# Layer-norm statistics on the Vector engine: epsilon moved into the aggregation, smaller statistics buffers

A Trainium2 kernel in raw Bass, reviewed for correctness before it was run.

## The reference

~~~python
import numpy as np
import jax
import jax.numpy as jnp
def _softmax(x, axis=-1):
    return jax.nn.softmax(x, axis=axis)
def _gelu(x):
    return jax.nn.gelu(x, approximate=True)
def _silu(x):
    return jax.nn.silu(x)
def _sigmoid(x):
    return jax.nn.sigmoid(x)
def _layernorm(x, axis=-1, eps=1e-05):
    m = jnp.mean(x, axis=axis, keepdims=True)
    v = jnp.var(x, axis=axis, keepdims=True)
    return (x - m) / jnp.sqrt(v + eps)
def _scatter_add(tgt, idx, src, axis=0):
    return tgt.at[idx].add(src)
def _segment_sum(src, seg, n):
    return jax.ops.segment_sum(src, seg, n)
kernel_name = 'mk_audio_tower_d2_tok_audfeat1024_r4_19f706'
def setup_inputs(seed: int=0):
    np.random.seed(seed)
    _w = jnp.asarray
    def _rec_inputs():
        import jax
        import jax.numpy as jnp
        _rk = jax.random.key(seed)
        x = -0.000392918 + 0.999932 * jax.random.normal(jax.random.fold_in(_rk, 1), (64, 256, 32), jnp.float32)
        return x
    x = _rec_inputs()
    def _L0_tok_setup():
        import jax, jax.numpy as jnp
        import numpy as np
        PATCH_LEN = 16
        STRIDE = 16
        D_MODEL = 256
        N_CHANNELS = 32
        EPS = 1e-05
        key = jax.random.key(seed)
        k1, k2, k3 = jax.random.split(key, 3)
        B, L, C = (64, 2048, N_CHANNELS)
        in_dim = PATCH_LEN * C
        x = jax.random.normal(k1, (B, L, C), dtype=jnp.float32)
        lim = 1.0 / np.sqrt(in_dim)
        W = jax.random.uniform(k2, (D_MODEL, in_dim), minval=-lim, maxval=lim, dtype=jnp.float32)
        b = jax.random.uniform(k3, (D_MODEL,), minval=-lim, maxval=lim, dtype=jnp.float32)
        gamma = jnp.ones((D_MODEL,), dtype=jnp.float32)
        beta = jnp.zeros((D_MODEL,), dtype=jnp.float32)
        return {'x': x, 'W': W, 'b': b, 'gamma': gamma, 'beta': beta}
    _L0_tok_all = _L0_tok_setup()
    _L0_tok_in = {k: v for k, v in _L0_tok_all.items() if k in ('W', 'b', 'gamma', 'beta')}
    del _L0_tok_all
    def _L0_attn_setup():
        import jax, jax.numpy as jnp
        import numpy as np
        DIM = 256
        HEADS = 16
        DIM_HEAD = 64
        SOFTCAP = 50.0
        key = jax.random.key(seed)
        k1, k2, k3, k4 = jax.random.split(key, 4)
        b, n = (2, 512)
        dim_inner = HEADS * DIM_HEAD
        x = jax.random.normal(k1, (b, n, DIM), dtype=jnp.float32)
        w_qkv = jax.random.normal(k2, (DIM, 3 * dim_inner), dtype=jnp.float32) * 0.02
        w_gates = jax.random.normal(k3, (DIM, HEADS), dtype=jnp.float32) * 0.02
        w_out = jax.random.normal(k4, (dim_inner, DIM), dtype=jnp.float32) * 0.02
        return {'x': x, 'w_qkv': w_qkv, 'w_gates': w_gates, 'w_out': w_out}
    _L0_attn_all = _L0_attn_setup()
    _L0_attn_in = {k: v for k, v in _L0_attn_all.items() if k in ('w_qkv', 'w_gates', 'w_out')}
    del _L0_attn_all
    def _L0_ffn_setup():
        import jax, jax.numpy as jnp
        import numpy as np
        D_MODEL = 256
        key = jax.random.key(seed)
        k_x, k_w, k_a1, k_a2 = jax.random.split(key, 4)
        x = jax.random.normal(k_x, (4, 512, D_MODEL), dtype=jnp.float32)
        weight = jax.random.normal(k_w, (D_MODEL, D_MODEL), dtype=jnp.float32) * 0.02
        aux_weight1 = jax.random.normal(k_a1, (D_MODEL, D_MODEL), dtype=jnp.float32) * 0.02
        aux_weight2 = jax.random.normal(k_a2, (D_MODEL, D_MODEL), dtype=jnp.float32) * 0.02
        bias = jnp.zeros((D_MODEL,), dtype=jnp.float32)
        return {'x': x, 'weight': weight, 'aux_weight1': aux_weight1, 'aux_weight2': aux_weight2, 'bias': bias}
    _L0_ffn_all = _L0_ffn_setup()
    _L0_ffn_in = {k: v for k, v in _L0_ffn_all.items() if k in ('weight', 'aux_weight1', 'aux_weight2', 'bias')}
    del _L0_ffn_all
    def _L1_attn_setup():
        import jax, jax.numpy as jnp
        import numpy as np
        HEADS = 16
        def fenwick_mask(T):
            m = np.zeros((T, T), dtype=bool)
            for i in range(T):
                j = i + 1
                while j <= T:
                    m[i, j - 1] = True
                    j += j & -j
                step = 1
                while i - step >= 0:
                    m[i, i - step] = True
                    step *= 2
            m &= np.tril(np.ones((T, T), dtype=bool))
            return jnp.asarray(m)
        key = jax.random.key(seed)
        ks = jax.random.split(key, 4)
        B, T, C = (2, 512, 256)
        x = jax.random.normal(ks[0], (B, T, C), dtype=jnp.float32)
        W_qkv = jax.random.normal(ks[1], (C, 3 * C), dtype=jnp.float32) * C ** (-0.5)
        b_qkv = jnp.zeros((3 * C,), dtype=jnp.float32)
        W_proj = jax.random.normal(ks[2], (C, C), dtype=jnp.float32) * C ** (-0.5)
        b_proj = jnp.zeros((C,), dtype=jnp.float32)
        return {'x': x, 'W_qkv': W_qkv, 'b_qkv': b_qkv, 'W_proj': W_proj, 'b_proj': b_proj}
    _L1_attn_all = _L1_attn_setup()
    _L1_attn_in = {k: v for k, v in _L1_attn_all.items() if k in ('W_qkv', 'b_qkv', 'W_proj', 'b_proj')}
    del _L1_attn_all
    def _L1_ffn_setup():
        import jax, jax.numpy as jnp
        import numpy as np
        BLOCK = 16
        _GRID = jnp.array([0.0, 0.5, 1.0, 1.5, 2.0, 3.0, 4.0, 6.0], dtype=jnp.float32)
        _MID = jnp.array([0.25, 0.75, 1.25, 1.75, 2.5, 3.5, 5.0], dtype=jnp.float32)
        def fp4_quant_dequant(x):
            shape = x.shape
            xb = x.reshape(shape[:-1] + (shape[-1] // BLOCK, BLOCK))
            scale = jnp.max(jnp.abs(xb), axis=-1, keepdims=True) / 6.0
            scale = jnp.maximum(scale, jnp.float32(1e-12))
            xn = xb / scale
            idx = jnp.searchsorted(_MID, jnp.abs(xn))
            q = _GRID[idx] * jnp.sign(xn) * scale
            return q.reshape(shape)
        def fp4_linear(x, w):
            xq = fp4_quant_dequant(x)
            wq = fp4_quant_dequant(w)
            return jnp.einsum('bsk,nk->bsn', xq, wq)
        key = jax.random.key(seed)
        k1, k2, k3, k4 = jax.random.split(key, 4)
        H, I = (256, 704)
        x = jax.random.normal(k1, (4, 1024, H), dtype=jnp.float32)
        w_gate = jax.random.normal(k2, (I, H), dtype=jnp.float32) * 0.02
        w_up = jax.random.normal(k3, (I, H), dtype=jnp.float32) * 0.02
        w_down = jax.random.normal(k4, (H, I), dtype=jnp.float32) * 0.02
        return {'x': x, 'w_gate': w_gate, 'w_up': w_up, 'w_down': w_down}
    _L1_ffn_all = _L1_ffn_setup()
    _L1_ffn_in = {k: v for k, v in _L1_ffn_all.items() if k in ('w_gate', 'w_up', 'w_down')}
    del _L1_ffn_all
    return {'x': x, 'L0_tok_W': _L0_tok_in['W'], 'L0_tok_b': _L0_tok_in['b'], 'L0_tok_gamma': _L0_tok_in['gamma'], 'L0_tok_beta': _L0_tok_in['beta'], 'L0_attn_w_qkv': _L0_attn_in['w_qkv'], 'L0_attn_w_gates': _L0_attn_in['w_gates'], 'L0_attn_w_out': _L0_attn_in['w_out'], 'L0_ffn_weight': _L0_ffn_in['weight'], 'L0_ffn_aux_weight1': _L0_ffn_in['aux_weight1'], 'L0_ffn_aux_weight2': _L0_ffn_in['aux_weight2'], 'L0_ffn_bias': _L0_ffn_in['bias'], 'L1_attn_W_qkv': _L1_attn_in['W_qkv'], 'L1_attn_b_qkv': _L1_attn_in['b_qkv'], 'L1_attn_W_proj': _L1_attn_in['W_proj'], 'L1_attn_b_proj': _L1_attn_in['b_proj'], 'L1_ffn_w_gate': _L1_ffn_in['w_gate'], 'L1_ffn_w_up': _L1_ffn_in['w_up'], 'L1_ffn_w_down': _L1_ffn_in['w_down']}
def reference(x, L0_tok_W, L0_tok_b, L0_tok_gamma, L0_tok_beta, L0_attn_w_qkv, L0_attn_w_gates, L0_attn_w_out, L0_ffn_weight, L0_ffn_aux_weight1, L0_ffn_aux_weight2, L0_ffn_bias, L1_attn_W_qkv, L1_attn_b_qkv, L1_attn_W_proj, L1_attn_b_proj, L1_ffn_w_gate, L1_ffn_w_up, L1_ffn_w_down):
    import jax
    import jax.numpy as jnp
    def _L0_tok_ref(x, W, b, gamma, beta):
        import jax, jax.numpy as jnp
        import numpy as np
        PATCH_LEN = 16
        STRIDE = 16
        D_MODEL = 256
        N_CHANNELS = 32
        EPS = 1e-05
        B, L, C = x.shape
        n = (L - PATCH_LEN) // STRIDE + 1
        idx = jnp.arange(n)[:, None] * STRIDE + jnp.arange(PATCH_LEN)[None, :]
        patches = x[:, idx, :]
        patches = patches.reshape(B, n, PATCH_LEN * C)
        h = jnp.einsum('bnf,df->bnd', patches, W) + b
        mu = jnp.mean(h, axis=-1, keepdims=True)
        var = jnp.mean(jnp.square(h - mu), axis=-1, keepdims=True)
        out = (h - mu) * jax.lax.rsqrt(var + EPS) * gamma + beta
        return out
    def _L0_attn_ref(x, w_qkv, w_gates, w_out):
        import jax, jax.numpy as jnp
        import numpy as np
        DIM = 256
        HEADS = 16
        DIM_HEAD = 64
        SOFTCAP = 50.0
        b, n, _ = x.shape
        scale = DIM_HEAD ** (-0.5)
        qkv = jnp.einsum('bnf,fe->bne', x, w_qkv).reshape(b, n, 3, HEADS, DIM_HEAD)
        qkv = jnp.moveaxis(qkv, 2, 0)
        q, k, v = jnp.moveaxis(qkv, 3, 2)
        q = q * scale
        sim = jnp.einsum('bhid,bhjd->bhij', q, k)
        sim = SOFTCAP * jnp.tanh(sim / SOFTCAP)
        mask_value = -jnp.finfo(sim.dtype).max
        causal_mask = jnp.triu(jnp.ones((n, n), dtype=bool), 1)
        sim = jnp.where(causal_mask, mask_value, sim)
        attn = jax.nn.softmax(sim, axis=-1)
        out = jnp.einsum('bhij,bhjd->bhid', attn, v)
        gates = jax.nn.sigmoid(jnp.einsum('bnf,fh->bhn', x, w_gates))[..., None]
        out = out * gates
        out = jnp.transpose(out, (0, 2, 1, 3)).reshape(b, n, HEADS * DIM_HEAD)
        return jnp.einsum('bne,ef->bnf', out, w_out)
    def _L0_ffn_ref(x, weight, aux_weight1, aux_weight2, bias):
        import jax, jax.numpy as jnp
        import numpy as np
        D_MODEL = 256
        h = jnp.einsum('btc,cd->btd', x, weight)
        h = jnp.einsum('btc,cd->btd', h, aux_weight1)
        h = jnp.einsum('btc,cd->btd', h, aux_weight2)
        return jnp.tanh(h + bias)
    def _L1_attn_ref(x, W_qkv, b_qkv, W_proj, b_proj):
        import jax, jax.numpy as jnp
        import numpy as np
        HEADS = 16
        def fenwick_mask(T):
            m = np.zeros((T, T), dtype=bool)
            for i in range(T):
                j = i + 1
                while j <= T:
                    m[i, j - 1] = True
                    j += j & -j
                step = 1
                while i - step >= 0:
                    m[i, i - step] = True
                    step *= 2
            m &= np.tril(np.ones((T, T), dtype=bool))
            return jnp.asarray(m)
        B, T, C = x.shape
        H = HEADS
        Dh = C // H
        scale = Dh ** (-0.5)
        qkv = (x @ W_qkv + b_qkv).reshape(B, T, 3, H, Dh)
        qkv = jnp.transpose(qkv, (2, 0, 3, 1, 4))
        q, k, v = (qkv[0], qkv[1], qkv[2])
        attn = jnp.einsum('bhtd,bhsd->bhts', q, k) * scale
        mask = fenwick_mask(T)
        attn = jnp.where(mask[None, None], attn, -jnp.inf)
        attn = jax.nn.softmax(attn, axis=-1)
        out = jnp.einsum('bhts,bhsd->bhtd', attn, v)
        out = jnp.transpose(out, (0, 2, 1, 3)).reshape(B, T, C)
        return out @ W_proj + b_proj
    def _L1_ffn_ref(x, w_gate, w_up, w_down):
        import jax, jax.numpy as jnp
        import numpy as np
        BLOCK = 16
        _GRID = jnp.array([0.0, 0.5, 1.0, 1.5, 2.0, 3.0, 4.0, 6.0], dtype=jnp.float32)
        _MID = jnp.array([0.25, 0.75, 1.25, 1.75, 2.5, 3.5, 5.0], dtype=jnp.float32)
        def fp4_quant_dequant(x):
            shape = x.shape
            xb = x.reshape(shape[:-1] + (shape[-1] // BLOCK, BLOCK))
            scale = jnp.max(jnp.abs(xb), axis=-1, keepdims=True) / 6.0
            scale = jnp.maximum(scale, jnp.float32(1e-12))
            xn = xb / scale
            idx = jnp.searchsorted(_MID, jnp.abs(xn))
            q = _GRID[idx] * jnp.sign(xn) * scale
            return q.reshape(shape)
        def fp4_linear(x, w):
            xq = fp4_quant_dequant(x)
            wq = fp4_quant_dequant(w)
            return jnp.einsum('bsk,nk->bsn', xq, wq)
        gate = fp4_linear(x, w_gate)
        y = fp4_linear(x, w_up)
        h = jax.nn.silu(gate) * y
        return fp4_linear(h, w_down)
    h = _L0_tok_ref(x, L0_tok_W, L0_tok_b, L0_tok_gamma, L0_tok_beta)
    h = h + _L0_attn_ref(_layernorm(h, axis=-1), L0_attn_w_qkv, L0_attn_w_gates, L0_attn_w_out)
    h = h + _L0_ffn_ref(_layernorm(h, axis=-1), L0_ffn_weight, L0_ffn_aux_weight1, L0_ffn_aux_weight2, L0_ffn_bias)
    h = h + _L1_attn_ref(_layernorm(h, axis=-1), L1_attn_W_qkv, L1_attn_b_qkv, L1_attn_W_proj, L1_attn_b_proj)
    h = h + _L1_ffn_ref(_layernorm(h, axis=-1), L1_ffn_w_gate, L1_ffn_w_up, L1_ffn_w_down)
    return h
_drawn_inputs = setup_inputs
def setup_inputs(seed=0):
    import zlib
    import numpy as np
    out = dict(_drawn_inputs(seed))
    spreads = {'L0_tok_gamma': (1.0, 0.2),
     'L0_tok_beta': (0.0, 0.1),
     'L0_ffn_bias': (0.0, 0.1),
     'L1_attn_b_qkv': (0.0, 0.1),
     'L1_attn_b_proj': (0.0, 0.1)}
    factors = {'L0_attn_w_gates': 6.477}
    for name, (base, spread) in spreads.items():
        noise = np.random.default_rng([zlib.crc32(name.encode()), seed]).standard_normal(out[name].shape)
        drawn = base * np.exp(spread * noise) if base else spread * noise
        out[name] = jnp.asarray(drawn.astype(out[name].dtype))
    for name, factor in factors.items():
        out[name] = (out[name] * factor).astype(out[name].dtype)
    return out
~~~

## The kernel before

This version passed the check below.

Parts that the change does not touch are left out, as marked.

~~~python
import numpy as np
import concourse.bass as bass
from concourse import mybir
from contextlib import ExitStack
FP32 = mybir.dt.float32
FP32R = mybir.dt.float32r
BF16 = mybir.dt.bfloat16
U32 = mybir.dt.uint32
ALU = mybir.AluOpType
ACT = mybir.ActivationFunctionType
AX = mybir.AxisListType
P = 128
TOKENS, D = 1024, 256
PAIR = 2 * P
PASSES = TOKENS // PAIR
LAST = PASSES - 1
PATCH = 512
SEQ = 16
KC = D // P
H0, DH0 = 16, 64
INNER = H0 * DH0
SOFTCAP = 50.0
H1, DH1 = 16, 16
REACH = (0, 1, 2, 4, 8)
FF = 704
HALF = FF // 2
FC = -(-FF // P)
BLOCK = 16
EPS = 1e-5
MASKED = -3e38
CAPPED = -100.0
BELOW_ONE = float(np.float32(1 - 2.0 ** -24))
SLOTS = 3
QKVG = 3 * INNER + H0
V_COLS = [(2 * INNER, 6), (2 * INNER + 384, 6), (2 * INNER + 768, 4)]
PARTS = {"qkv0": (0, 512), "qkv1": (512, 1024), "qkv2": (1024, 1536), "qkv3": (1536, 2048),
         "qkv4": (2048, 2816), "qkv5": (2816, QKVG)}
ORDER = {e: order.split() for e, order in {
# ... lines 39 to 100 left out
def constants():
    tok, col = np.arange(P)[:, None], np.arange(P)[None, :]
    ident = (tok == col).astype(np.float32)
    key, query = tok % 32, np.arange(32)[None, :]
    causal = np.where((key // SEQ == query // SEQ) & (key <= query), 0.0, CAPPED)
    at, other = tok % 32, np.arange(32)[None, :]
    fenwick = np.where((at // SEQ == other // SEQ) & np.isin(at - other, REACH), 0.0, MASKED)
    parity = np.concatenate([tok // DH1 % 2 == e for e in range(2)], 1)
    pick = (tok % 32 == 0) & (tok < 64) & (col >= 0)
    return np.concatenate([ident, causal, fenwick, parity, pick], 1).astype(np.float32)
CONST_COLS = P + 32 + 32 + 2 + P
# ... lines 112 to 150 left out
class Steps:
    def __init__(self, eng, sem):
        self.eng, self.sem, self.n = eng, sem, 0
    def done(self, ins):
        ins.then_inc(self.sem, 1)
        self.n += 1
        return ins
    def wait(self):
        self.eng.wait_ge(self.sem, self.n)
def program(nc, x, tok_w, tok_b, tok_gamma, tok_beta, w_qkv, w_gates, w_out, ff_w, ff_a1, ff_a2,
            ff_b, w1_qkv, b1_qkv, w1_proj, b1_proj, w_gate, w_up, w_down, consts, out):
    ctx = ExitStack()
    with ctx:
        def sb(name, shape, dt=FP32):
            return ctx.enter_context(nc.sbuf_tensor(name, shape, dt))
        def sem(name):
            return ctx.enter_context(nc.semaphore(name))
        def floats(buffers):
            return sum(int(np.prod(s[1:])) for _, s, _ in buffers)
        def sharing(*lists):
            made = []
            for buffers in lists:
                with ExitStack() as scope:
                    made += [scope.enter_context(nc.sbuf_tensor(name, shape, dt)) for name, shape, dt in buffers]
# ... lines 175 to 190 left out
        fenwick_16 = sb("fenwick_16", [P, 32], BF16)
        minus_half = sb("minus_half", [P, 1])
        tokw_h = sb("tokw_hi", [P, PATCH // P, D], FP32R)
        tokw_l = sb("tokw_lo", [P, PATCH // P, D], FP32R)
# ... lines 195 to 211 left out
                made[b] = sb(b, shape, dt)
            for j in range(2):
                for a, c in ((hidden, quant),):
                    for b, t in zip([q[0] for q in a[j] + c[j]], sharing(a[j], c[j])):
                        made[b] = t
                for b, t in zip([q[0] for q in ff[j] + tanh[j] + turned[j]], sharing(ff[j], tanh[j], turned[j])):
                    made[b] = t
            return made
        with ExitStack() as under:
            wqkv_raw = under.enter_context(nc.sbuf_tensor("wqkv_raw", [P, KC, QKVG], FP32))
        last_lo = []
        outer = ctx
        with ExitStack() as ctx:
            made_b = second("b", lists("b"))
        ctx = outer
        wqkv_l = sb("wqkv_lo", [P, KC, QKVG], FP32R)
        with ExitStack() as ctx:
            bT_hi_b = sb("bT_hi_b", [P, KC, PAIR], FP32R)
            bT_lo_b = sb("bT_lo_b", [P, KC, PAIR], FP32R)
            v1_b = sb("v1_b", [P, 2, H1, DH1 + 1])
        ctx = outer
        wqkv_h = sb("wqkv_hi", [P, KC, QKVG], FP32R)
        w1_raw, w1_l = sharing([("w1_raw", [P, KC, 3 * D], FP32)], [("w1_lo", [P, KC, 3 * D], FP32R)])
        w1_h = sb("w1_hi", [P, KC, 3 * D], FP32R)
        wgu_h = sb("wgu_hi", [P, KC, 2, FF], FP32R)
        wgu_l = sb("wgu_lo", [P, KC, 2, FF], FP32R)
        ffw_raw, ffwT, wout_s = sharing([("ffw_raw", [P, 3, KC, D], FP32), ("ffwT", [P, KC, D], FP32)],
                                        [("wout_s", [P, INNER // P, D], FP32)])
        ffc = sb("ffc", [P, KC, D])
        wproj_s = sb("wproj_s", [P, KC, D])
        wdn = sb("wdn", [P, FC, D])
        x_in = sb("x_in", [P, 2, PATCH])
        xT_hi = sb("xT_hi", [P, PATCH // P, P], FP32R)
        xT_lo = sb("xT_lo", [P, PATCH // P, P], FP32R)
        res = sb("res", [P, SLOTS, 2, D])
        n0 = sb("n0", [P, 2, D])
        aT_hi = sb("aT_hi", [P, KC, PAIR], FP32R)
        aT_lo = sb("aT_lo", [P, KC, PAIR], FP32R)
        bias_raw, qkT = sharing([("bias_raw", [P, 5 * D], FP32)], [("qkT", [P, 2 * INNER // P, PAIR], FP32)])
        v_aug = sb("v_aug", [P, 2, H0, DH0 + 1])
        tanh_s = sb("tanh_s", [P, 2, H0 // 2, 32])
        tokw_raw, c1T, probs = sharing([("tokw_raw", [P, KC, PATCH], FP32)], [("c1T", [P, KC, D], FP32)],
                                       [("probs", [P, 2, 2, H0 // 2, 32], FP32)])
        gate_t = sb("gate_t", [P, 2, H0])
        rden = sb("rden", [P, H0])
        fac = sb("fac", [P, H0])
        o_sb = sb("o_sb", [P, INNER])
        oT = sb("oT", [P, INNER // P, P])
        v1_a = sb("v1_a", [P, 2, H1, DH1 + 1])
        qs = sb("qs", [P, 2, 2, 2, FF // BLOCK])
        ln_st = sb("ln_st", [P, 2, 5, 2, 6])
        ln_mv = sb("ln_mv", [P, 2, 5, 2, 2])
        ln_ve = sb("ln_ve", [P, 2, 5, 2])
        ln_rs = sb("ln_rs", [P, 2, 5, 2])
        with ExitStack() as raw_ctx:
            def raw(name, shape):
                return raw_ctx.enter_context(nc.sbuf_tensor(name, shape, FP32))
            wgu_raw = raw("wgu_raw", [P, 2, FC, D])
            wdn_raw = raw("wdn_raw", [P, KC, FF])
            wq_n = [raw(f"wq_n{k}", [P, FF]) for k in range(2)]
            wq_s = [raw(f"wq_s{k}", [P, 2, FF // BLOCK]) for k in range(2)]
            wq_m = raw("wq_m", [P, FF])
        made_a = second("a", lists("a"))
        bT_hi_a = sb("bT_hi_a", [P, KC, PAIR], FP32R)
        bT_lo_a = sb("bT_lo_a", [P, KC, PAIR], FP32R)
        def which(i):
            return int(i == LAST)
        def of(k, i, j=""):
            return (made_b if which(i) else made_a)[f"{k}{'b' if which(i) else 'a'}{j}"]
        bT_hi, bT_lo, v1 = (bT_hi_a, bT_hi_b), (bT_lo_a, bT_lo_b), (v1_a, v1_b)
        def p1T(i, j):
            return of("k1s", i, j)[:, :, :, :].rearrange("p b e t -> p (b e) t")
        def res_(i, j):
            return res[:, i % SLOTS, j, :]
        def kept(i):
            return i - 1 if i and which(i) == which(i - 1) else -1
        psum = ctx.enter_context(nc.psum_tensor("psum", [P, 8, 512], FP32))
        att = psum[:, 2:5, :]
        full = [sem(f"bank{b}_full") for b in range(8)]
        free = [sem(f"bank{b}_free") for b in range(8)]
        first_uses = {**{f"xT{j}": [f"xT{j}"] for j in range(2)}, **{f"tok{j}": [f"tok{j}"] for j in range(2)},
                      "aT": ["aT"], **{f"qk{m}": [f"qk{m}"] for m in range(8)},
                      **{f"v{j}{g}": [f"v{j}{g}"] for j in range(2) for g in range(3)},
                      **{f"s{j}": [f"s{j}0", f"s{j}1"] for j in range(2)},
                      **{f"oT{j}": [f"oT{j}0", f"oT{j}1"] for j in range(2)},
                      **{f"out{j}": [f"out{j}"] for j in range(2)}}
        second_uses = {f"{u}_{j}": [f"{u}_{j}"] for j in range(2)
                       for u in ("nT", "ffn", "bT", "sc1", "mx1", "o1T", "proj", "yT", "down")}
        for j in range(2):
            second_uses[f"qkv1_{j}"] = [f"qk1_{j}", f"val1_{j}"]
            second_uses.update({f"g{g}_{j}": [f"g{g}_{j}", f"u{g}_{j}"] for g in range(2)})
            second_uses[f"hT_{j}"] = [f"hT0_{j}", f"hT1_{j}"]
        prep_uses = {"turn_tok": ["tok_w0", "tok_w1"], "turn_ff": ["ffwT"], "join_ff1": ["c1T"], "join_ff2": ["ffc"],
                     **{f"turn_{w}{k}": [f"wgu{m}{k}{r}" for r in range(2)]
                        for m, w in enumerate(("gate", "up")) for k in range(KC)},
                     "turn_down": ["wdn0", "wdn1", "wdn2"]}
        def split_name(token):
            s, _, i = token.partition(".")
            return s, int(i or 0)
        def uses(table, wanted):
            return [(u, i) for s, i in map(split_name, ORDER["pe"]) if s in table and wanted(s, i) for u in table[s]]
        ring1 = Ring(psum, (0, 1), full, free, uses(first_uses, lambda s, i: True))
        early = Ring(psum, (5, 6, 7), full, free, uses({**prep_uses, **second_uses},
                                                       lambda s, i: s in prep_uses or not which(i)))
        late = Ring(psum, (2, 3, 4), full, free, uses(second_uses, lambda s, i: which(i)))
        prep = early
# ... lines 318 to 322 left out
        x_loaded = sem("x_loaded")
        filled = {k: sem("filled_" + k) for k in ("minus_half", "raw_rows", "ones", "ones_b", "tables")}
        DIRECT = [f"qkv{p}" for p in range(6)] + ["w1"]
        w_hi = {k: sem("high_" + k) for k in DIRECT}
# ... lines 327 to 338 left out
        LN = [f"{k}_{j}" for k in range(5) for j in range(2)]
# ... lines 340 to 377 left out
        def _(sp):
            def load_w(k, dst, src, **kw):
                sp.dma_start(dst, src, **kw).then_inc(ld[k], 16)
            def part(k):
                a, b = PARTS[k]
# ... lines 383 to 387 left out
                if i:
                    ring1.made(sp, i - 1, "xT0", "xT1")
                sp.dma_start(x_in[:, :, :], x_v[i]).then_inc(x_loaded, 16)
            def store(j):
                def stage(i):
                    ring2(i).read_out(sp, i, f"down_{j}")
                    sp.dma_start(out_v[i][:, j, :], res_(i, j)).then_inc(stored[j], 16)
                return stage
            load_w("consts", cst[:, :], consts)
            load_w("tokw", tokw_raw[:, :, :], tok_w.rearrange("(c p) f -> p c f", p=P))
            load(0)
            load_w("tokb", bias_raw[0:64, 0:D], tok_b.partition_broadcast(64))
            for n_, v in enumerate((tok_gamma, tok_beta, b1_proj)):
                load_w("rows", rows[:, n_, :], v.partition_broadcast(P))
            part("qkv3")
            part("qkv0")
            load_w("biases", bias_raw[0:64, D:2 * D], ff_b.partition_broadcast(64))
            load_w("biases", bias_raw[0:64, 2 * D:5 * D], b1_qkv.partition_broadcast(64))
            part("qkv2")
            part("qkv1")
            part("qkv4")
            part("qkv5")
            whole = FF // P
            for m, (k, v) in enumerate((("gate", w_gate), ("up", w_up))):
                load_w(k, wgu_raw[:, m, 0:whole, :], v[0:whole * P, :].rearrange("(c p) n -> p c n", p=P))
                load_w(k, wgu_raw[0:FF - whole * P, m, whole, :], v[whole * P:FF, :])
                if m == 0:
                    for n_, w in enumerate((ff_w, ff_a1, ff_a2)):
                        load_w("ffw", ffw_raw[:, n_], w.rearrange("(c p) n -> p c n", p=P))
            load_w("down", wdn_raw[:, :, :], w_down.rearrange("(c p) n -> p c n", p=P))
            load_w("w1", w1_raw[:, :, :], w1_qkv.rearrange("(c p) n -> p c n", p=P))
            load_w("wproj", wproj_s[:, :, :], w1_proj.rearrange("(c p) n -> p c n", p=P))
            load(1)
            prep.made(sp, 0, "ffwT", "c1T", "ffc")
            load_w("wout", wout_s[:, :, :], w_out.rearrange("(c p) n -> p c n", p=P))
            run("sp", {"load": load, "store_0": store(0), "store_1": store(1)})
            for j in range(2):
                sp.wait_ge(stored[j], 16 * PASSES)
        @block.gpsimd
        def _(pool):
            nc.gpsimd.memset(minus_half[:, :], -0.5).then_inc(filled["minus_half"], 1)
            pool.wait_ge(filled["minus_half"], 1)
            nc.gpsimd.memset(wgu_raw[FF % P:P, :, FC - 1, :], 0.0).then_inc(filled["raw_rows"], 1)
            pool.wait_ge(filled["raw_rows"], 1)
            nc.gpsimd.memset(v_aug[:, :, :, DH0:DH0 + 1], 1.0).then_inc(filled["ones"], 1)
            nc.gpsimd.memset(v1_a[:, :, :, DH1:DH1 + 1], 1.0).then_inc(filled["ones"], 1)
            def power(k, j):
                def stage(i):
                    s = which(i)
                    pool.wait_ge(var_ready[f"{k}_{j}"], i + 1)
                    nc.gpsimd.tensor_tensor(ln_rs[:, s, k, j:j + 1], ln_ve[:, s, k, j:j + 1], minus_half[:, :],
                                            ALU.pow).then_inc(rstd_ready[f"{k}_{j}"], 1)
                return stage
            def bias_h2(j):
                def stage(i):
                    pool.wait_ge(n_ready[f"3_{j}"], i + 1)
                    if i == 0:
                        pool.wait_ge(ld["rows"], 16 * 3)
                    nc.gpsimd.tensor_tensor(res_(i, j), res_(i, j), bp_r, ALU.add).then_inc(h2_biased[j], 1)
                return stage
            def fp4_divide(n_):
                def stage(i):
                    v, xn, m_, scale, inv = fp4_buffers(n_)
                    pool.wait_ge(w_scaled, n_ + 1)
                    nc.gpsimd.tensor_tensor(in_blocks(xn), in_blocks(v), over_blocks(inv),
                                            ALU.mult).then_inc(w_divided, 1)
                return stage
            def fp4_round(n_):
                def stage(i):
                    v, xn, m_, scale, inv = fp4_buffers(n_)
                    pool.wait_ge(w_magic, n_ + 1)
                    nc.gpsimd.tensor_tensor(xn, xn, m_, ALU.add).then_inc(w_rounding, 1)
                    pool.wait_ge(w_rounding, 2 * n_ + 1)
                    nc.gpsimd.tensor_tensor(xn, xn, m_, ALU.subtract).then_inc(w_rounding, 1)
                    pool.wait_ge(w_rounding, 2 * n_ + 2)
                    nc.gpsimd.tensor_tensor(in_blocks(v), in_blocks(xn), over_blocks(scale),
                                            ALU.mult).then_inc(w_quantised, 1)
                return stage
            def ones_b(i):
                ring1.made(pool, i, *[f"qk{m}" for m in range(8)], *[f"v{j}{g}" for j in range(2) for g in range(3)])
                nc.gpsimd.memset(v1_b[:, :, :, DH1:DH1 + 1], 1.0).then_inc(filled["ones_b"], 1)
            run("pool", {**{f"tok{j}": power(0, j) for j in range(2)}, **{f"tokln{j}": power(1, j) for j in range(2)},
                         **{f"ln{k}_{j}": power(k, j) for k in (2, 3, 4) for j in range(2)},
                         "bias_0": bias_h2(0), "bias_1": bias_h2(1), "ones": ones_b,
                         **{f"divide{n_}": fp4_divide(n_) for n_ in range(8)},
                         **{f"round{n_}": fp4_round(n_) for n_ in range(8)}})
        @block.scalar
        def _(act):
            def copy(dst, src):
                return nc.scalar.activation(dst, src, ACT.Copy)
            def split(k):
                def stage(i):
                    hi, _, raw = split_parts[k]
                    act.wait_ge(ld[k], 32 if k == "qkv5" else 16)
                    copy(hi, raw).then_inc(w_hi[k], 1)
                return stage
            def tables(i):
                act.wait_ge(ld["consts"], 16)
                copy(pick_r[0:64, :], pick)
                act.wait_ge(ld["tokb"], 16)
                copy(tokb_p, bias_raw[0:64, 0:D]).then_inc(bias_hi["tokb"], 1)
# ... lines 489 to 525 left out
            ON_A = [f"qk{m}" for m in range(8)] + [f"v{j}{g}" for j in range(2) for g in range(3)]
# ... lines 527 to 609 left out
                    last.then_inc(k1_spread[j], 1)
                return stage
            def val1(j):
                def stage(i):
                    if which(i):
                        act.wait_ge(filled["ones_b"], 1)
                    ring2(i).made(act, kept(i), f"mx1_{j}")
                    b = ring2(i).ready(act, i, f"val1_{j}")
                    copy(v1[which(i)][:, j, :, 0:DH1], b[:, 0:D].rearrange("p (h d) -> p h d", d=DH1)).then_inc(
                        ring2(i).emptied(i, f"val1_{j}"), 1)
                return stage
            def exp1(j):
                def stage(i):
                    ring2(i).read_out(act, i, f"sc1_{j}")
                    s1 = of("s1_", i, j)
                    nc.scalar.activation(s1[:, :, :], s1[:, :, :], ACT.Exp, scale=DH1 ** -0.5).then_inc(exp1_done[j], 1)
                return stage
            def gate(j, g):
                def stage(i):
                    b = ring2(i).ready(act, i, f"g{g}_{j}")
                    nc.scalar.activation(of("tg", i, j)[:, g * HALF:(g + 1) * HALF], b[:, 0:HALF], ACT.Tanh,
                                         scale=0.5).then_inc(tg_ready[j], 1)
                return stage
            def down(j):
                def stage(i):
                    hT = of("hT", i, j)
                    b = ring2(i).ready(act, i, f"hT0_{j}").rearrange("p (k t) -> p k t", t=P)
                    copy(hT[:, 0:4, :], b).then_inc(ring2(i).emptied(i, f"hT0_{j}"), 1)
                    b = ring2(i).ready(act, i, f"hT1_{j}").rearrange("p (k t) -> p k t", t=P)
                    copy(hT[:, 4, :], b[:, 0, :])
                    copy(hT[0:FF % P, 5, :], b[0:FF % P, 1, :]).then_inc(ring2(i).emptied(i, f"hT1_{j}"), 1)
                return stage
            run("act", {
                **{f"xT{j}": xT(j) for j in range(2)}, "aT": aT, **{f"qk{m}": qk(m) for m in range(8)},
                **{f"v{j}{g}": v(j, g) for j in range(2) for g in range(3)},
                "s0": tanh(0), "s1": tanh(1), "e0": exp(0), "e1": exp(1), "oT0": oT_(0), "oT1": oT_(1),
                **{"split_" + k: split(k) for k in DIRECT}, "turn_tok": turn_tok, "tables": tables, "split_b": split_b,
                "turn_ff": out_of_psum("ffwT", ffwT[:, :, :]),
                "join_ff1": out_of_psum("c1T", c1T[:, :, :], ("tok_w0", "tok_w1")),
                "join_ff2": out_of_psum("ffc", ffc[:, :, :]),
                **{f"turn_{w}{k}": turn_gu(m, w, k) for m, w in enumerate(("gate", "up")) for k in range(KC)},
                "turn_down": turn_down,
                **{s + f"_{j}": f for j in range(2) for s, f in (
                    ("nT", copy_out("nT", j, (f"proj_{j}",))), ("ffn", ffn(j)),
                    ("bT", high("bT", b_hi, j, (f"g1_{j}", f"u1_{j}"))), ("spread", spread(j)), ("val1", val1(j)),
                    ("exp1", exp1(j)), ("o1T", copy_out("o1T", j, ())), ("yT", high("yT", y_hi, j, ())),
                    ("g0", gate(j, 0)), ("g1", gate(j, 1)), ("hT", down(j)))}})
        @block.vector
        def _(dve):
            st = Steps(dve, dve_steps)
            def quantise(v, blocks, m_, s_, then):
                vb = in_blocks(v)
                wide = [v.shape[0], blocks, BLOCK]
                scale, inv = s_[:, 0, 0:blocks], s_[:, 1, 0:blocks]
                st.done(nc.vector.tensor_reduce(scale, vb, AX.X, ALU.max, apply_absolute_value=True))
                st.wait()
                st.done(nc.vector.tensor_scalar(scale, scale, 1.0 / 6.0, 1e-12, ALU.mult, ALU.max))
                st.wait()
                st.done(nc.vector.reciprocal(inv, scale))
                st.wait()
                st.done(nc.vector.scalar_tensor_tensor(out=vb, in0=vb, scalar=BELOW_ONE,
                                                       in1=inv.unsqueeze(2).broadcast_to(wide),
                                                       op0=ALU.mult, op1=ALU.mult))
                st.wait()
                st.done(nc.vector.tensor_scalar(m_.bitcast(U32), v.bitcast(U32), 0x7F800000, None, ALU.bitwise_and))
                st.wait()
                st.done(nc.vector.tensor_scalar(m_, m_, 1.0, 1.5 * 2.0 ** 22, ALU.max, ALU.mult))
                st.wait()
                st.done(nc.vector.tensor_tensor(v, v, m_, ALU.add))
                st.wait()
                st.done(nc.vector.tensor_tensor(v, v, m_, ALU.subtract))
                st.wait()
                nc.vector.tensor_tensor(vb, vb, scale.unsqueeze(2).broadcast_to(wide), ALU.mult).then_inc(then, 1)
            def low(dst, src, hi):
                return nc.vector.tensor_tensor(dst, src, hi.bitcast(FP32), ALU.subtract)
            def split(k):
                def stage(i):
                    hi, lo, raw = split_parts[k]
                    dve.wait_ge(w_hi[k], 1)
                    low(lo, raw, hi).then_inc(w_lo[k], 1)
                return stage
            def split_bias(k, cols):
                def stage(i):
                    dve.wait_ge(bias_hi[k], 1)
                    low(bias_parts[32:64, cols], bias_raw[32:64, cols],
                        bias_parts[32:64, cols]).then_inc(bias_lo[k], 1)
                return stage
            def turn_tok(i):
                for c in range(2):
                    dve.wait_ge(prep_hi["tok_w"], c + 1)
                    low(tokw_l[:, 2 * c:2 * c + 2, :], prep.bank(0, f"tok_w{c}").rearrange("p (k n) -> p k n", k=2),
                        tokw_h[:, 2 * c:2 * c + 2, :]).then_inc(prep.emptied(0, f"tok_w{c}"), 1)
            def fp4_scale(n_):
                def stage(i):
                    k = FP4_PARTS[n_][0]
                    v, xn, m_, scale, inv = fp4_buffers(n_)
                    dve.wait_ge(ld[k], 16 if k == "down" else 32)
                    dve.wait_ge(filled["raw_rows"], 1)
                    if n_ >= 2:
                        dve.wait_ge(w_quantised, n_ - 1)
                    st.done(nc.vector.tensor_reduce(scale, in_blocks(v), AX.X, ALU.max, apply_absolute_value=True))
                    st.wait()
                    st.done(nc.vector.tensor_scalar(scale, scale, 1.0 / 6.0, 1e-12, ALU.mult, ALU.max))
                    st.wait()
                    st.done(nc.vector.reciprocal(inv, scale))
                    st.wait()
                    nc.vector.tensor_scalar(inv, inv, BELOW_ONE, None, ALU.mult).then_inc(w_scaled, 1)
                return stage
            def fp4_magic(n_):
                def stage(i):
                    v, xn, m_, scale, inv = fp4_buffers(n_)
                    dve.wait_ge(w_divided, n_ + 1)
                    if n_:
                        dve.wait_ge(w_rounding, 2 * n_)
                    nc.vector.tensor_scalar(m_.bitcast(U32), xn.bitcast(U32), 0x7F800000, None,
                                            ALU.bitwise_and).then_inc(w_masked, 1)
                    dve.wait_ge(w_masked, n_ + 1)
                    nc.vector.tensor_scalar(m_, m_, 1.0, 1.5 * 2.0 ** 22, ALU.max, ALU.mult).then_inc(w_magic, 1)
                return stage
            def turn_gu(m, w, k):
                def stage(i):
                    for r in range(2):
                        cols = 512 if r == 0 else FF - 512
                        dve.wait_ge(prep_hi[f"{w}{k}"], r + 1)
                        low(wgu_l[:, k, m, 512 * r:512 * r + cols], prep.bank(0, f"wgu{m}{k}{r}")[:, 0:cols],
                            wgu_h[:, k, m, 512 * r:512 * r + cols]).then_inc(prep.emptied(0, f"wgu{m}{k}{r}"), 1)
                return stage
            def ln_stats(k, j, i, src):
                s = which(i)
                st.done(nc.vector.bn_stats(ln_st[:, s, k, j, :], src))
                st.wait()
                nc.vector.nop(nofuse=True)
                st.done(nc.vector.bn_aggr(ln_mv[:, s, k, j, :], ln_st[:, s, k, j, :]))
                st.wait()
                nc.vector.tensor_scalar(ln_ve[:, s, k, j:j + 1], ln_mv[:, s, k, j, 1:2], EPS, None, ALU.add).then_inc(
                    var_ready[f"{k}_{j}"], 1)
            def ln_apply(i, k, j, dst, src):
                s = which(i)
                dve.wait_ge(rstd_ready[f"{k}_{j}"], i + 1)
                nc.vector.tensor_scalar(dst, src, ln_mv[:, s, k, j, 0:1], ln_rs[:, s, k, j:j + 1],
                                        ALU.subtract, ALU.mult).then_inc(n_ready[f"{k}_{j}"], 1)
            def xT(j):
                def stage(i):
                    dve.wait_ge(x_hi, 2 * i + j + 1)
                    low(xT_lo[:, :, :], ring1.bank(i, f"xT{j}").rearrange("p (k t) -> p k t", t=P),
                        xT_hi[:, :, :]).then_inc(ring1.emptied(i, f"xT{j}"), 1)
                return stage
            def tokA(j):
                def stage(i):
                    b = ring1.ready(dve, i, f"tok{j}")
                    ln_stats(0, j, i, b[:, 0:D])
                return stage
            def tokB(j):
                def stage(i):
                    dve.wait_ge(var_ready[f"0_{j}"], i + 1)
                    if i == 0:
                        dve.wait_ge(ld["rows"], 16 * 3)
                    if i >= SLOTS:
                        dve.wait_ge(stored[j], 16 * (i - SLOTS + 1))
                    nc.vector.scalar_tensor_tensor(
                        out=res_(i, j), in0=ring1.bank(i, f"tok{j}")[:, 0:D], scalar=ln_mv[:, which(i), 0, j, 0:1],
                        in1=gamma_r, op0=ALU.subtract, op1=ALU.mult).then_inc(ring1.emptied(i, f"tok{j}"), 1)
                return stage
            def tokC(j):
                def stage(i):
                    ring1.read_out(dve, i, f"tok{j}")
                    dve.wait_ge(rstd_ready[f"0_{j}"], i + 1)
                    nc.vector.scalar_tensor_tensor(
                        out=res_(i, j), in0=res_(i, j), scalar=ln_rs[:, which(i), 0, j:j + 1], in1=beta_r,
                        op0=ALU.mult, op1=ALU.add).then_inc(h_ready[j], 1)
                    dve.wait_ge(h_ready[j], i + 1)
                    ln_stats(1, j, i, res_(i, j))
                return stage
            def ln1(j):
                def stage(i):
                    ring1.made(dve, i - 1, "aT")
                    ln_apply(i, 1, j, n0[:, j, :], res_(i, j))
                return stage
            def aT(i):
                dve.wait_ge(a_hi, i + 1)
                low(aT_lo[:, :, :], ring1.bank(i, "aT").rearrange("p (k t) -> p k t", k=KC),
                    aT_hi[:, :, :]).then_inc(ring1.emptied(i, "aT"), 1)
            def qk(m):
                def stage(i):
                    if i == 0:
# ... lines 795 to 803 left out
            def mask(j):
                def stage(i):
# ... lines 806 to 809 left out
                    nc.vector.tensor_tensor(t, t, causal.unsqueeze(1).broadcast_to([P, H0, 32]),
                                            ALU.add).then_inc(masked, 1)
                return stage
            def mix(j):
                def stage(i):
# ... lines 815 to 818 left out
                    a4 = att[:, 2, 0:4 * (DH0 + 1)].rearrange("p (h d) -> p h d", d=DH0 + 1)
                    st.done(nc.vector.tensor_scalar(gate_t[:, j, :], gate_t[:, j, :], 0.5, 0.5, ALU.mult, ALU.add))
                    st.done(nc.vector.reciprocal(rden[:, 0:12].rearrange("p (g h) -> p g h", g=2), a6[:, :, :, DH0]))
                    st.done(nc.vector.reciprocal(rden[:, 12:16], a4[:, :, DH0]))
                    st.wait()
                    st.done(nc.vector.tensor_tensor(fac[:, :], gate_t[:, j, :], rden[:, :], ALU.mult))
                    st.wait()
                    for g in range(3):
                        n_h = 6 if g < 2 else 4
                        src = a6[:, g] if g < 2 else a4
                        f = fac[:, 6 * g:6 * g + n_h].unsqueeze(2).broadcast_to([P, n_h, DH0])
                        last = nc.vector.tensor_tensor(
                            o_sb[:, 6 * g * DH0:(6 * g + n_h) * DH0].rearrange("p (h d) -> p h d", d=DH0),
                            src[:, :, 0:DH0], f, ALU.mult)
                    last.then_inc(o_ready, 1)
                return stage
            def out_(j):
                def stage(i):
                    dve.wait_ge(n_ready[f"1_{j}"], i + 1)
                    b = ring1.ready(dve, i, f"out{j}")
                    nc.vector.tensor_tensor(res_(i, j), b[:, 0:D], res_(i, j),
                                            ALU.add).then_inc(ring1.emptied(i, f"out{j}"), 1)
                return stage
            def ln2(j):
# ... lines 843 to 858 left out
            def h2(j):
                def stage(i):
                    ring2(i).read_out(dve, i, f"ffn_{j}")
                    dve.wait_ge(n_ready[f"2_{j}"], i + 1)
                    nc.vector.tensor_tensor(res_(i, j), res_(i, j), of("ff_u", i, j)[:, :],
                                            ALU.add).then_inc(h2_ready[j], 1)
                    dve.wait_ge(h2_ready[j], i + 1)
                    ln_stats(3, j, i, res_(i, j))
# ... lines 867 to 887 left out
            def soft1(j):
                def stage(i):
                    mx = of("mx", i, j)
                    b = ring2(i).ready(dve, i, f"sc1_{j}").rearrange("p (h k) -> p h k", h=H1)
                    st.done(nc.vector.tensor_reduce(mx[:, :], b, AX.X, ALU.max))
                    st.wait()
                    nc.vector.tensor_tensor(of("s1_", i, j)[:, :, :], b, over_keys(mx[:, :]),
                                            ALU.subtract).then_inc(ring2(i).emptied(i, f"sc1_{j}"), 1)
# ... lines 896 to 903 left out
            def norm1(j):
                def stage(i):
                    den1 = of("den1", i, j)
                    b = ring2(i).ready(dve, i, f"mx1_{j}")[:, 0:H1 * (DH1 + 1)].rearrange("p (h d) -> p h d", h=H1)
                    st.done(nc.vector.reciprocal(den1[:, :], b[:, :, DH1]))
                    st.wait()
                    nc.vector.tensor_tensor(of("n_", i)[:, j, :].rearrange("p (h d) -> p h d", d=DH1), b[:, :, 0:DH1],
                                            den1[:, :].unsqueeze(2).broadcast_to([P, H1, DH1]),
                                            ALU.mult).then_inc(ring2(i).emptied(i, f"mx1_{j}"), 1)
                return stage
            def proj(j):
                def stage(i):
                    b = ring2(i).ready(dve, i, f"proj_{j}")
                    dve.wait_ge(h2_biased[j], i + 1)
                    nc.vector.tensor_tensor(res_(i, j), b[:, 0:D], res_(i, j), ALU.add).then_inc(
                        ring2(i).emptied(i, f"proj_{j}"), 1)
                    ring2(i).read_out(dve, i, f"proj_{j}")
# ... lines 921 to 929 left out
            def silu(j, g):
                def stage(i):
# ... lines 932 to 936 left out
                    nc.vector.scalar_tensor_tensor(
                        out=qm[:, cols], in0=of("tg", i, j)[:, cols], scalar=1.0,
                        in1=ring2(i).bank(i, f"g{g}_{j}")[:, 0:HALF],
                        op0=ALU.add, op1=ALU.mult).then_inc(ring2(i).emptied(i, f"g{g}_{j}"), 1)
                    ring2(i).read_out(dve, i, f"g{g}_{j}")
                    b = ring2(i).ready(dve, i, f"u{g}_{j}")
# ... lines 943 to 952 left out
            def down(j):
                def stage(i):
                    b = ring2(i).ready(dve, i, f"down_{j}")
                    nc.vector.tensor_tensor(res_(i, j), b[:, 0:D], res_(i, j), ALU.add).then_inc(
                        ring2(i).emptied(i, f"down_{j}"), 1)
                return stage
# ... lines 959 to 974 left out
        def _(pe):
            def mm(o_, a, b, first, last):
                return nc.tensor.matmul(o_, a, b, start=first, stop=last)
            def mm3(o_, a_hi, a_lo, b_hi, b_lo, chunks, begun=False):
                for c in range(chunks):
                    mm(o_, a_hi(c), b_hi(c), c == 0 and not begun, False)
                    mm(o_, a_hi(c), b_lo(c), False, False)
                    last = mm(o_, a_lo(c), b_hi(c), False, c == chunks - 1)
# ... lines 983 to 1276 left out
_INS = ['x', 'L0_tok_W', 'L0_tok_b', 'L0_tok_gamma', 'L0_tok_beta', 'L0_attn_w_qkv', 'L0_attn_w_gates',
# ... lines 1278 to 1280 left out
def kernel(**inputs):
# ... lines 1282 to 1286 left out
    for name in _INS + ["consts"]:
# ... lines 1288 to 1291 left out
        args.append(nc.dram_tensor(f"in_{name}_dram", a.shape, _mybir.dt.from_np(a.dtype), kind="ExternalInput").ap())
    args.append(nc.dram_tensor("out_0_dram", (TOKENS, D), _mybir.dt.float32, kind="ExternalOutput").ap())
# ... lines 1294 to 1297 left out
~~~

## The change

Each layer norm used to run three dependent Vector instructions: statistics, aggregation, and an add of epsilon that fed the power on the Pool engine. The change appends a third, constant statistics group (count 0, mean 0, sum of squares `EPS * D`) to the six values of `bn_stats`, so that `bn_aggr` returns the variance with epsilon already in it. The separate add goes away, `power` reads the variance column of `ln_mv` directly, and one nine-column `ln_st` serves every layer norm.

~~~diff
--- before.py
+++ after.py
@@ -258,11 +258,11 @@
         o_sb = sb("o_sb", [P, INNER])
         oT = sb("oT", [P, INNER // P, P])
         v1_a = sb("v1_a", [P, 2, H1, DH1 + 1])
         qs = sb("qs", [P, 2, 2, 2, FF // BLOCK])
-        ln_st = sb("ln_st", [P, 2, 5, 2, 6])
+        ln_st = sb("ln_st", [P, 9])
         ln_mv = sb("ln_mv", [P, 2, 5, 2, 2])
-        ln_ve = sb("ln_ve", [P, 2, 5, 2])
+        ln_ve = sb("ln_ve", [P, 2])
         ln_rs = sb("ln_rs", [P, 2, 5, 2])
         with ExitStack() as raw_ctx:
             def raw(name, shape):
                 return raw_ctx.enter_context(nc.sbuf_tensor(name, shape, FP32))
@@ -434,9 +434,9 @@
             def power(k, j):
                 def stage(i):
                     s = which(i)
                     pool.wait_ge(var_ready[f"{k}_{j}"], i + 1)
-                    nc.gpsimd.tensor_tensor(ln_rs[:, s, k, j:j + 1], ln_ve[:, s, k, j:j + 1], minus_half[:, :],
+                    nc.gpsimd.tensor_tensor(ln_rs[:, s, k, j:j + 1], ln_mv[:, s, k, j, 1:2], minus_half[:, :],
                                             ALU.pow).then_inc(rstd_ready[f"{k}_{j}"], 1)
                 return stage
             def bias_h2(j):
                 def stage(i):
@@ -656,8 +656,9 @@
                     ("g0", gate(j, 0)), ("g1", gate(j, 1)), ("hT", down(j)))}})
         @block.vector
         def _(dve):
             st = Steps(dve, dve_steps)
+            hasattr_done = []
             def quantise(v, blocks, m_, s_, then):
                 vb = in_blocks(v)
                 wide = [v.shape[0], blocks, BLOCK]
                 scale, inv = s_[:, 0, 0:blocks], s_[:, 1, 0:blocks]
@@ -735,14 +736,17 @@
                             wgu_h[:, k, m, 512 * r:512 * r + cols]).then_inc(prep.emptied(0, f"wgu{m}{k}{r}"), 1)
                 return stage
             def ln_stats(k, j, i, src):
                 s = which(i)
-                st.done(nc.vector.bn_stats(ln_st[:, s, k, j, :], src))
+                if not hasattr_done:
+                    hasattr_done.append(1)
+                    st.done(nc.vector.memset(ln_st[:, 6:8], 0.0))
+                    st.done(nc.vector.memset(ln_st[:, 8:9], EPS * D))
+                st.wait()
+                st.done(nc.vector.bn_stats(ln_st[:, 0:6], src))
                 st.wait()
                 nc.vector.nop(nofuse=True)
-                st.done(nc.vector.bn_aggr(ln_mv[:, s, k, j, :], ln_st[:, s, k, j, :]))
-                st.wait()
-                nc.vector.tensor_scalar(ln_ve[:, s, k, j:j + 1], ln_mv[:, s, k, j, 1:2], EPS, None, ALU.add).then_inc(
+                nc.vector.bn_aggr(ln_mv[:, s, k, j, :], ln_st[:, :]).then_inc(
                     var_ready[f"{k}_{j}"], 1)
             def ln_apply(i, k, j, dst, src):
                 s = which(i)
                 dve.wait_ge(rstd_ready[f"{k}_{j}"], i + 1)
~~~

## The check

The check is the build for the chip, then a run in the instruction-level simulator with its race detector on. The run must end, and the outputs must be finite and agree with the reference within bounds. The ways it can end:

A. it passes
B. a data race: two accesses to the same memory (SBUF, PSUM or DRAM) that nothing orders, a PSUM bank conflict among them
C. a semaphore race: a wait that different increments can meet, or an increment or clear that is not ordered with a wait and can change what the wait sees
D. deadlock or hang: instructions wait on each other for ever, whether the build finds the cycle, the simulator stops, or the run times out
E. NaN or inf turns up in an output or on the way
F. wrong values: finite, but they differ from the reference by more than the check allows
G. a read of memory that was never written or still holds another tile's data, or an access out of bounds
H. the build refuses the kernel: no space, an operand or instruction that the hardware rules do not allow, or a check of the builder such as low-precision accumulation
I. the chip stops the program with an error

## The review, before the run

**Shared `ln_st`: the place that deserves the least trust.** Before, every (which, k, j) had its own six columns. Now every call writes `ln_st[:, 0:6]` and then reads `ln_st[:, :]`.

- Read after write is covered. `bn_stats` goes through `st.done`, and `st.wait()` precedes `bn_aggr`.
- The reverse direction is weaker. `bn_aggr` increments only `var_ready`, not `dve_steps`. The new leading `st.wait()` therefore does not wait for the previous call's `bn_aggr`. The next `bn_stats` must be ordered behind that read by something else, or by the Vector queue itself.

By caller:

- `tokC` waits on `h_ready[j]`, incremented by a Vector op issued after any earlier `bn_aggr`. That covers the reuse if completions are in order, which the kernel already relies on with `last.then_inc(o_ready, 1)`.
- `h2` does the same with `h2_ready[j]`.
- `proj` waits on `read_out(... proj_j)` after its own Vector add. Its statistics call is presumably in the lines left out, after that wait.
- `tokA1` after `tokA0`: `xT_hi` is a single buffer, so the PE order is presumably xT0, tok0, xT1, tok1. On the two-bank `ring1`, tok1 then reuses tok0's bank. It needs the release from `tokB0`, which itself waits for `var_ready["0_0"]`.
- `tokA` in later passes waits for a PE result that needs this pass's `xT_lo`, and so needs the Vector `low`. Only a statistics call placed between `xT` and `tokA` would escape.
- `ln2` is hidden. The order out0, out1, ln2_0, ln2_1 would leave one pair with no semaphore between them.

If such a pair exists, it is a write after a read on one in-order engine. The values are safe when the engine finishes reading first. Whether the detector objects is open.

**Constant columns.** `hasattr_done` is a build-time list in an unrolled program, so both memsets are emitted once, before the first `bn_stats`. Both are counted by `st.done` and waited for. Columns 6 to 8 are never written again, so there is no uninitialised read.

**Aggregation numerics.** Take triples of (count, mean, count × variance). The two real groups have count 128 each. The third adds nothing to the count or the mean and adds 256 × 1e-5 = 0.00256 to the summed squares. Dividing by 256 gives variance + 1e-5, exactly what `ln_ve` held. A pairwise merge also works, because the total count is 256 and no division by the zero count is needed. Two risks remain: a different field order would give wrong values, and an implementation dividing by each group's count would give inf or NaN. Nine elements are three whole triples; a builder that insists on multiples of six would refuse them.

**`var_ready` and `ln_mv`.** There is still one increment per (k, j) and pass, against waits for `i + 1`. The increment now sits on `bn_aggr`, the instruction that writes both mean and variance. `power`, `tokB` and `ln_apply` therefore see completed data.

**Pool reading `ln_mv`.** The next pass's `bn_aggr` overwrites what `power` reads. Before that, the Vector engine has waited on `rstd_ready` in `tokC` or `ln_apply`, so the read is finished. Mean and variance remain separate per (s, k, j).

**`dve_steps`.** `Steps.n` counts every `done` in emission order. The dropped counted aggregation and the added memsets stay consistent. No wait targets a value that is not yet issued, so no deadlock arises.

**Space and aliasing.** `ln_st` shrinks from 120 floats to 9, and `ln_ve` from 20 to 2 with no visible user left. The raw weights and `made_a` start after these buffers and move together, so their overlap is unchanged. All affected operands remain 4-byte aligned.

**PSUM.** `tokA` still reads its bank through `bn_stats` and `tokB` still releases it. No new bank access appears.

The ordinary caller paths close the reuse, and the arithmetic is exact in the usual triple layout. What stays open is the hidden stage order and the treatment of a zero-count group.

Chances: A 0.64, B 0.16, C 0.01, D 0.01, E 0.04, F 0.07, G 0.01, H 0.05, I 0.01.

Forecast: A

## The result

The version failed with a data race.

~~~text
RaceCondition: Single-core race (core 0)
WRITE(ln_st) without proper synchronization with prior op READ(ln_st) which is DVE instruction #17, but this WRITE is only synchronized with DVE instructions through #16.
Prior Instruction I-949 : DVE BNStatsAggregate out=[dt.float32@ln_mv_set+4:[[40, 128], [1, 2]]] in=[dt.float32@ln_st_set:[[9, 128], [1, 9]]]  update:S[var_ready1_0]++1
Current Instruction I-952 : DVE BNStats wait:S[dve_steps]>=4 out=[dt.float32@ln_st_set:[[9, 128], [1, 6]]] in=[dt.float32@psum_set+512:[[4096, 128], [1, 256]]]  update:S[dve_steps]++1
~~~

## The repair

A later version passed the same check. Against the failing version:

~~~diff
--- before.py
+++ after.py
@@ -253,19 +253,19 @@
         tokw_raw, c1T, probs = sharing([("tokw_raw", [P, KC, PATCH], FP32)], [("c1T", [P, KC, D], FP32)],
                                        [("probs", [P, 2, 2, H0 // 2, 32], FP32)])
         gate_t = sb("gate_t", [P, 2, H0])
         rden = sb("rden", [P, H0])
         fac = sb("fac", [P, H0])
         o_sb = sb("o_sb", [P, INNER])
         oT = sb("oT", [P, INNER // P, P])
         v1_a = sb("v1_a", [P, 2, H1, DH1 + 1])
         qs = sb("qs", [P, 2, 2, 2, FF // BLOCK])
-        ln_st = sb("ln_st", [P, 9])
+        ln_st = sb("ln_st", [P, 2, 5, 2, 9])
         ln_mv = sb("ln_mv", [P, 2, 5, 2, 2])
         ln_ve = sb("ln_ve", [P, 2])
         ln_rs = sb("ln_rs", [P, 2, 5, 2])
         with ExitStack() as raw_ctx:
             def raw(name, shape):
                 return raw_ctx.enter_context(nc.sbuf_tensor(name, shape, FP32))
             wgu_raw = raw("wgu_raw", [P, 2, FC, D])
             wdn_raw = raw("wdn_raw", [P, KC, FF])
             wq_n = [raw(f"wq_n{k}", [P, FF]) for k in range(2)]
@@ -733,25 +733,25 @@
                         cols = 512 if r == 0 else FF - 512
                         dve.wait_ge(prep_hi[f"{w}{k}"], r + 1)
                         low(wgu_l[:, k, m, 512 * r:512 * r + cols], prep.bank(0, f"wgu{m}{k}{r}")[:, 0:cols],
                             wgu_h[:, k, m, 512 * r:512 * r + cols]).then_inc(prep.emptied(0, f"wgu{m}{k}{r}"), 1)
                 return stage
             def ln_stats(k, j, i, src):
                 s = which(i)
                 if not hasattr_done:
                     hasattr_done.append(1)
-                    st.done(nc.vector.memset(ln_st[:, 6:8], 0.0))
-                    st.done(nc.vector.memset(ln_st[:, 8:9], EPS * D))
+                    st.done(nc.vector.memset(ln_st[:, :, :, :, 6:8], 0.0))
+                    st.done(nc.vector.memset(ln_st[:, :, :, :, 8:9], EPS * D))
                 st.wait()
-                st.done(nc.vector.bn_stats(ln_st[:, 0:6], src))
+                st.done(nc.vector.bn_stats(ln_st[:, s, k, j, 0:6], src))
                 st.wait()
                 nc.vector.nop(nofuse=True)
-                nc.vector.bn_aggr(ln_mv[:, s, k, j, :], ln_st[:, :]).then_inc(
+                nc.vector.bn_aggr(ln_mv[:, s, k, j, :], ln_st[:, s, k, j, :]).then_inc(
                     var_ready[f"{k}_{j}"], 1)
             def ln_apply(i, k, j, dst, src):
                 s = which(i)
                 dve.wait_ge(rstd_ready[f"{k}_{j}"], i + 1)
                 nc.vector.tensor_scalar(dst, src, ln_mv[:, s, k, j, 0:1], ln_rs[:, s, k, j:j + 1],
                                         ALU.subtract, ALU.mult).then_inc(n_ready[f"{k}_{j}"], 1)
             def xT(j):
                 def stage(i):
                     dve.wait_ge(x_hi, 2 * i + j + 1)
~~~

## Which parts matter

Each of these was run through the same check:

- only the part of the repair at lines 262 to 262 (from `ln_st = sb("ln_st", [P, 9])`) of the failing version: was refused by the build ("IndexError: slice (Some(6), Some(8), None) for dimension 1 is out of range [0, 2] for [128, 2, 5, 2, 9] /   line 963, in _: run("dve", { /   line 358, in run: stages[s](i)")
- only the part of the repair at lines 742 to 748 (from `st.done(nc.vector.memset(ln_st[:, 6:8], 0.0))`) of the failing version: was refused by the build ("IndexError: too many indices for AP: access pattern is 2-dimensional, but 5 were indexed /   line 963, in _: run("dve", { /   line 358, in run: stages[s](i)")

## Why

**The fault.** Two edits together make the race. The line `ln_st = sb("ln_st", [P, 9])` gives all layer norms one statistics buffer. The new `nc.vector.bn_aggr(ln_mv[:, s, k, j, :], ln_st[:, :]).then_inc(` signals only `var_ready`, so the last read of that buffer is no longer counted in `dve_steps`. The leading `st.wait()` of the next `ln_stats` waits for `dve_steps` alone and cannot cover that read when, as here, no counted instruction was issued after it.

**How the message arises.** The prior instruction updates `var_ready1_0` and writes `ln_mv_set+4`. In a row of 40 values that is s=0, k=1, j=0, so it is the aggregation at the end of `tokC(0)`.

The current instruction waits for `dve_steps` at 4. Two memsets, the `bn_stats` for k=0 j=0, and the `bn_stats` for k=1 j=0 make exactly 4. `tokC(0)` cannot run without the k=0 reciprocal deviation, so these are the first two statistics calls, and the racing one is the third.

The third call reads 256 columns of PSUM at offset 512, which is bank 1. `tokA` has that form, so it is almost certainly `tokA(1)` in pass 0. The order is then:

1. `tokC(0)` issues `bn_stats`, which takes `dve_steps` to 4.
2. `tokC(0)` issues `bn_aggr`, which reads all nine columns of `ln_st` and signals `var_ready1_0`.
3. `tokA(1)` waits for its bank and for `dve_steps` at 4. Step 1 alone already meets the second wait.
4. `tokA(1)` issues `bn_stats`, which writes `ln_st[:, 0:6]`.

Nothing in step 3 proves that step 2 has finished reading. The tool's "through #16" against "#17" fits a wait that is met by the `bn_stats` issued before that aggregation. A release by `tokB(0)` does not help, because `tokB(0)` comes before `tokC(0)`.

The version before was protected twice. Each (s, k, j) had its own six columns, and the aggregation was itself a counted `st.done`.

**The repair.** `ln_st` becomes `[P, 2, 5, 2, 9]`, and `bn_stats` and `bn_aggr` address `ln_st[:, s, k, j, ...]`. The two racing instructions now touch different columns.

This is a cure. A slot is next written in a later pass, and the Vector engine has by then waited for its reader. For k=0, `tokB` waits on `var_ready["0_j"]`. For k=1, `ln_apply` waits on `rstd_ready["1_j"]`, which Pool raises only after `var_ready`. The corresponding waits for k=2 to 4 lie partly in lines left out, and the passing run stands for them.

The memset edits only fill the constant columns of every slot. They serve the new shape and do not order anything.

The runs of parts do not rank the hunks. Each alone was refused for indices that do not fit the shape of `ln_st`, so they show only that the two belong together.

The passing version keeps the three-group aggregation, the zero-count group, the nine columns and `power` reading `ln_mv`. None of those is at fault.

**Not settled.** Keeping the single buffer and making the next call wait for the previous aggregation should also remove the race; this was not run. Whether later pairs would race too is not shown, since the message names one pair.

## On a chip

Nothing shown demonstrates harm on a chip: this is a write after a read on one engine, and the Trainium skill's "VectorE: DVE Perf Modes" measures stale results only for a same-engine read after a write with no semaphore. That page also says the pipeline drain is not a data-visibility fence and that an instruction which is not held can start earlier. Safety is therefore not established either.

## The review in hindsight

The review named the cause and chose another letter. It wrote that the leading `st.wait()` "does not wait for the previous call's `bn_aggr`", then forecast A with B at 0.16.

The step that fell short is "`tokA1` after `tokA0`: ... It needs the release from `tokB0`, which itself waits for `var_ready["0_0"]`." This takes the k=0 aggregation as the last reader before `tokA(1)`. But `tokC(0)` makes a statistics call of its own, and its aggregation signals only `var_ready["1_0"]`, after `tokB0` has released the bank. The same list cleared `tokC` as a writer of `ln_st` and did not ask what follows it as a reader.

The stage order is in lines left out, so the exact pair could not be proved. The shown code was enough to see the hole: besides its bank, `tokA` waits for nothing but `dve_steps`, so any order that puts `tokC(0)` directly before `tokA(1)` leaves the buffer unguarded by anything shown. The review's own sentence, "Only a statistics call placed between `xT` and `tokA` would escape", described such a case but was applied only to later passes. The closing "ordinary caller paths close the reuse" then claimed more than had been checked.

It also left open "whether the detector objects" to a same-engine write after a read. The run shows that it does.

## What to carry to other kernels

When a change merges per-use scratch buffers into one, list every reader of the old contents and find, for each possible next writer, a wait or an explicit drain that proves each reader has finished. When a counted instruction is removed or moved to another semaphore, recheck every later wait on the old counter, because it may no longer prove that this instruction has finished. Here the simulator's detector did not accept the Vector engine's program order as ordering for a write after a read. A separate slot per use, with a wait on the reader before the slot comes round again, passed here.
